# A change to a kernel

A Trainium2 kernel in raw Bass. Each change is traced through the code before it is run; then its result is given, and at the end why.

## The inputs

From the reference program:

~~~python
kernel_name = 'mk_seq_postln_d1_jaxref_r4_702da6'
_drawn_inputs = setup_inputs
def setup_inputs(seed: int=0):
    np.random.seed(seed)
    _w = jnp.asarray
    def _L0_attn_setup():
        import jax, jax.numpy as jnp
        import numpy as np
        B, T, D = (4, 512, 256)
        def ste_sign(x):
            return jax.lax.stop_gradient(jnp.sign(x) - x) + x
        key = jax.random.key(seed)
        kx, kq, kk, kv = jax.random.split(key, 4)
        return {'x': jax.random.normal(kx, (B, T, D), dtype=jnp.float32), 'bv_q': jax.random.normal(kq, (D,), dtype=jnp.float32) * 0.02, 'bv_k': jax.random.normal(kk, (D,), dtype=jnp.float32) * 0.02, 'bv_v': jax.random.normal(kv, (D,), dtype=jnp.float32) * 0.02}
    _L0_attn_in = _L0_attn_setup()
    def _L0_ffn_setup():
        import math
        import jax, jax.numpy as jnp
        import numpy as np
        CAPACITY_FACTOR = 1.25
        key = jax.random.key(seed)
        ks = jax.random.split(key, 5)
        B, S, H, F, E = (4, 1024, 256, 256, 32)
        scale_in = 1.0 / math.sqrt(H)
        scale_mid = 1.0 / math.sqrt(F)
        return {'x': jax.random.normal(ks[0], (B, S, H), dtype=jnp.float32), 'w_router': jax.random.normal(ks[1], (H, E), dtype=jnp.float32) * scale_in, 'w_gate': jax.random.normal(ks[2], (E, H, F), dtype=jnp.float32) * scale_in, 'w_up': jax.random.normal(ks[3], (E, H, F), dtype=jnp.float32) * scale_in, 'w_down': jax.random.normal(ks[4], (E, F, H), dtype=jnp.float32) * scale_mid}
    _L0_ffn_in = _L0_ffn_setup()
    _d = {'L0_attn_x': _L0_attn_in['x'], 'L0_attn_bv_q': _L0_attn_in['bv_q'], 'L0_attn_bv_k': _L0_attn_in['bv_k'], 'L0_attn_bv_v': _L0_attn_in['bv_v'], 'L0_ffn_w_router': _L0_ffn_in['w_router'], 'L0_ffn_w_gate': _L0_ffn_in['w_gate'], 'L0_ffn_w_up': _L0_ffn_in['w_up'], 'L0_ffn_w_down': _L0_ffn_in['w_down']}
    _x0 = _d['L0_attn_x']
    _d['L0_attn_x'] = jax.random.normal(jax.random.fold_in(jax.random.key(seed), 1), (4, 2048, 256), dtype=_x0.dtype)
    del _x0
    return _d
def setup_inputs(seed=0):
    import zlib
    import numpy as np
    out = dict(_drawn_inputs(seed))
    spreads = {}
    factors = {}
    for name, (base, spread) in spreads.items():
        noise = np.random.default_rng([zlib.crc32(name.encode()), seed]).standard_normal(out[name].shape)
        drawn = base * np.exp(spread * noise) if base else spread * noise
        out[name] = jnp.asarray(drawn.astype(out[name].dtype))
    for name, factor in factors.items():
        out[name] = (out[name] * factor).astype(out[name].dtype)
    return out
~~~

## The kernel

This version passes the check below. Parts that the changes do not touch are left out, as marked.

~~~python
from contextlib import ExitStack
import numpy as np
import concourse.bass as bass
from concourse import mybir
ALU = mybir.AluOpType
ACT = mybir.ActivationFunctionType
AX_X = mybir.AxisListType.X
F32 = mybir.dt.float32
F32R = mybir.dt.float32r
BF16 = mybir.dt.bfloat16
U32 = mybir.dt.uint32
P = 128
EPS = 1e-5
MASKED = -30000.0
SKIP = 65536.0
NOBODY = 1 << 20
# ... lines 17 to 37 stand in the diff
    NT = B * T // P
    NG = T // GQ
    DC, FC = D // P, F // P
    N_TOK = B * T
    CAP = -(-5 * N_TOK // (4 * E))
    ROW = D + 2
    CT = -(-CAP // P)
# ... lines 45 to 49 left out
    STEPS = [(g, j) for g in range(NG) for j in range(GT * g + GT)]
    OFF = [0, 4, 12, 24]
    NS = len(STEPS)
    END = [OFF[g] + GT * g + GT for g in range(NG)]
# ... lines 54 to 59 left out
    with ExitStack() as ctx:
        def sb(name, shape, dt):
            return ctx.enter_context(nc.sbuf_tensor(name, shape, dt))
        def sem(name):
            return ctx.enter_context(nc.semaphore(name))
        ps = ctx.enter_context(nc.psum_tensor("ps", [P, 8, 512], F32))
        ident = sb("ident", [P, P], F32)
        identb = sb("identb", [P, P], BF16)
        tri = sb("tri", [P, P], BF16)
        onesb = sb("onesb", [P, P], BF16)
        maskb = sb("maskb", [P, P], BF16)
        iota_e = sb("iota_e", [P, GT, E], F32)
# ... lines 72 to 79 stand in the diff
        v_hl = sb("v_hl", [P, 2, T // P, D], F32R)
        sgn = sb("sgn", [P, GT, D], BF16)
        q_t = sb("q_t", [P, DC, T], BF16)
# ... lines 83 to 91 stand in the diff
        alone = sb("alone", [P, 2, GT, D], F32)
        x1_t = sb("x1_t", [P, DC, GQ], F32)
        lg = sb("lg", [P, GT, E], F32)
# ... lines 95 to 97 left out
        hot = sb("hot", [P, GT, E], BF16)
        below = sb("below", [P, GT, E], F32)
        sg = sb("sg", [P, 2, GT, E], F32)
        quot = sb("quot", [P, GT, E], F32)
# ... lines 102 to 108 left out
        r_flat = hl_ring[:, :, :, :].rearrange("p a r t -> p (a r t)")
        XN = DC * CAP
        x_h, x_l = (r_flat[:, n * 2 * XN:(n + 1) * 2 * XN].rearrange("p (s k t) -> p s k t", s=2, t=CAP)
                    for n in range(2))
        a_flat = a_ring[:, :, :].rearrange("p r t -> p (r t)")
        HN = FC * CAP
        act_s = a_flat[:, 0:HN].rearrange("p (k t) -> p k t", k=FC)
# ... lines 116 to 122 stand in the diff
        ids = sb("ids", [P, U, CT], U32)
        o_s = alone[:, :, 0:CT, :]
        x_in = [sem(f"x_in{q}") for q in range(NG)]
        small_in = sem("small_in")
        zero_step = sem("zero_step")
        zero_out = sem("zero_out")
        consts = sem("consts")
        consts_step = sem("consts_step")
# ... lines 131 to 136 stand in the diff
        qt_ready = sem("qt_ready")
        kt_ready = sem("kt_ready")
        scores_ready = sem("scores_ready")
        a_ready = sem("a_ready")
# ... lines 141 to 148 stand in the diff
        rstd_step = sem("rstd_step")
        x1_ready = sem("x1_ready")
        x1_turned = sem("x1_turned")
        x1t_ready = sem("x1t_ready")
        logits_done = sem("logits_done")
        lg_ready = sem("lg_ready")
# ... lines 155 to 157 left out
        sg_ready = sem("sg_ready")
        counts_done = sem("counts_done")
        pos_read = sem("pos_read")
        seen_ready = sem("seen_ready")
        gate_step = sem("gate_step")
# ... lines 163 to 189 left out
        def atleast(eng, s, value, settle=False):
            if isinstance(value, int) and value <= 0:
                return
            if settle and not isinstance(value, int):
                value = eng.to_reg(value)
                eng.wait_ge(consts, 9)
            eng.wait_ge(s, value)
        block = ctx.enter_context(nc.Block())
        M0, M1 = 6, 7
# ... lines 199 to 201 left out
        @block.sync
        def _(sp):
            def load_x(b, q):
# ... lines 205 to 213 stand in the diff
            sp.wait_ge(zero_step, 3)
            zrows = buf_rows.rearrange("(n p r) w -> n p (r w)", p=P, r=ZR)
            for n in range(SLOTS // (P * ZR)):
                sp.dma_start(zrows[n], zero).then_inc(zero_out, 16)
            def store_alone(G, par):
                atleast(sp, alone_ready, G + 1)
                dst = out_rows[bass.ds(G * GQ, GQ), :].rearrange("(i p) d -> p i d", p=P)
                sp.dma_start(dst, alone[:, par, :, :]).then_inc(alone_out[par], 16)
            with sp.Fori(1, B) as b:
                for q in range(NG):
                    sp.wait_ge(v_ready, (b - 1) * NG + q + 1)
                    sp.wait_ge(sgn_ready, (b - 1) * NG + q + 1)
                    load_x(b, q)
                    store_alone((b - 1) * NG + q, q % 2)
            def load_raw(e, s):
                for n, w in enumerate((w_gate, w_up, w_down)):
                    sp.dma_start(raw[:, s, 2 * n:2 * n + 2, :],
                                 w[e].rearrange("(c p) f -> p c f", p=P)).then_inc(raw_in[s], 16)
            def load_xs(e, s):
                rows = buf_rows[bass.ds(e * CAP, CAP), :]
                sp.dma_start(xs[:, s, 0:CFULL, :],
                             rows[0:CFULL * P, :].rearrange("(i p) w -> p i w", p=P)).then_inc(xs_in[s], 16)
# ... lines 236 to 242 stand in the diff
            for par in range(2):
                sp.wait_ge(scattered[par], 16 * GT * B * NG // 2)
            for e in range(U):
                load_xs(e, e)
            with sp.Fori(0, (E - U) // U) as R:
                for i in range(U):
                    e = R * U + i
                    sp.wait_ge(z_step, (e + 1) * CT)
                    sp.wait_ge(ids_ready, e + 1)
                    load_xs(e + U, i)
                    sp.wait_ge(wh_ready, e + 1)
                    sp.wait_ge(wl_ready, e + 1)
                    sp.wait_ge(y_done, (e + 1) * CT)
                    load_raw(e + U, i)
            for par in range(2):
                sp.wait_ge(alone_out[par], 16 * B * NG // 2)
        @block.gpsimd
        def _(pool):
            g_ = nc.gpsimd
            g_.memset(zero, 0.0).then_inc(zero_step, 1)
# ... lines 263 to 265 left out
            g_.memset(ident[:, :], 0.0).then_inc(consts_step, 1)
            g_.memset(identb[:, :], 0.0).then_inc(consts_step, 1)
            g_.memset(tri[:, :], 1.0).then_inc(consts_step, 1)
            g_.memset(maskb[:, :], 0.0).then_inc(consts_step, 1)
            g_.memset(onesb[:, :], 1.0).then_inc(consts, 1)
            g_.memset(mhalf[:, :], -0.5).then_inc(consts, 1)
            g_.memset(mone[:, :], -1.0).then_inc(consts, 1)
            pool.wait_ge(consts_step, 4)
            for m in (ident, identb):
                g_.affine_select(out=m[:, :], in_=m[:, :], compare_op=ALU.not_equal, fill=1.0, base=0,
                                 pattern=[[-1, P]], channel_multiplier=1).then_inc(consts, 1)
            g_.affine_select(out=tri[:, :], in_=tri[:, :], compare_op=ALU.is_ge, fill=0.0, base=0,
                             pattern=[[1, P]], channel_multiplier=-1).then_inc(consts, 1)
            g_.affine_select(out=maskb[:, :], in_=maskb[:, :], compare_op=ALU.is_ge, fill=MASKED, base=0,
                             pattern=[[1, P]], channel_multiplier=-1).then_inc(consts, 1)
            g_.iota(iota_e[:, :, :], pattern=[[0, GT], [1, E]], base=0, channel_multiplier=0,
# ... lines 282 to 292 stand in the diff
                atleast(pool, alone_ready, G, settle=True)
                base = G * RN
                atleast(pool, x1_ready, G * GT, settle=True)
                var = mv[:, :, 1]
                g_.tensor_scalar(small[:, 0, :], var, EPS, None, ALU.add).then_inc(rstd_step, 1)
                atleast(pool, rstd_step, base + 1, settle=True)
                g_.tensor_tensor(small[:, 1, :], small[:, 0, :], mhalf[:, :], ALU.pow).then_inc(rstd_step, 1)
                atleast(pool, rstd_step, base + 2, settle=True)
                g_.tensor_tensor(small[:, 2, :], var, small[:, 1, :], ALU.mult).then_inc(rstd_step, 1)
                atleast(pool, rstd_step, base + 3, settle=True)
                g_.tensor_tensor(small[:, 3, :], small[:, 2, :], small[:, 1, :], ALU.mult).then_inc(rstd_step, 1)
                atleast(pool, rstd_step, base + 4, settle=True)
                g_.tensor_scalar(small[:, 4, :], small[:, 3, :], EPS / 4, None, ALU.add).then_inc(rstd_step, 1)
                atleast(pool, rstd_step, base + 5, settle=True)
                g_.tensor_tensor(small[:, 5, :], small[:, 4, :], mhalf[:, :], ALU.pow).then_inc(rstd_step, 1)
            def rows_alone(G, half, par):
                atleast(pool, rstd_step, G * RN + RN, settle=True)
                atleast(pool, x1_ready, (G + 1) * GT, settle=True)
                atleast(pool, alone_out[par], half * 16, settle=True)
                g_.tensor_tensor(alone[:, par, :, :], xrow[:, par, :, 0:D],
                                 small[:, 5, :].unsqueeze(2).broadcast_to([P, GT, D]), ALU.mult)\
                    .then_inc(alone_ready, 1)
                g_.tensor_copy(xrow[:, par, :, D + 1].bitcast(U32), tok[:, :]).then_inc(tok_step, 1)
                atleast(pool, tok_step, G * 2 + 1, settle=True)
                g_.tensor_scalar(tok[:, :], tok[:, :], float(GQ), None, ALU.add).then_inc(tok_step, 1)
                atleast(pool, tok_step, G * 2 + 2, settle=True)
            def scatter(G, par):
                atleast(pool, gate_ready, G + 1, settle=True)
                atleast(pool, slot_ready, G + 1, settle=True)
                for i in range(GT):
                    g_.indirect_dma_start(
                        out=buf_rows, out_offset=bass.IndirectOffsetOnAxis(ap=slot[:, par, i:i + 1], axis=0),
                        in_=xrow[:, par, i, :], in_offset=None, bounds_check=SLOTS - 1,
                        oob_is_err=False).then_inc(scattered[par], 16)
# ... lines 327 to 363 stand in the diff
                if n // 2 > 1 or not isinstance(R, int) or R > 0:
                    atleast(pool, os_out[p], 16 * CT * (R * (U // 2) + n // 2 - 1), settle=True)
                for t, rows in ((slice(0, CFULL), P), (slice(CFULL, CT), CREST)):
                    g_.tensor_copy(ids[0:rows, n % U, t], xs[0:rows, n % U, t, D + 1].bitcast(U32))\
                        .then_inc(ids_half, 1)
                atleast(pool, ids_half, 2 * e + 2, settle=True)
                pool.sem_inc(ids_ready, 1)
            def second_rstd(R, n):
                e, p = R * U + n, n % 2
                atleast(pool, zmv_ready, (e + 1) * CT, settle=True)
                g_.tensor_scalar(zrs[:, p, 0, :], zmv[:, p, :, 1], EPS / 4, None, ALU.add).then_inc(zr_step, 1)
                g_.tensor_tensor(zrs[:, p, 3, :], zmv[:, p, :, 0], mone[:, 0:CT], ALU.mult).then_inc(zr_step, 1)
# ... lines 376 to 394 left out
            for par in range(2):
                pool.wait_ge(alone_out[par], 16 * B * NG // 2)
# ... lines 397 to 415 left out
            for par in range(2):
                pool.wait_ge(os_out[par], 16 * CT * E // 2)
        @block.scalar
        def _(act):
# ... lines 420 to 437 stand in the diff
                act.wait_ge(scores_ready, n + 1)
                atleast(act, al_ready, n - RING + 1)
                atleast(act, pv_done, n - RING + 1)
                r = k % RING
                s_.activation(a_ring[:, r, lo:GQ], ps[:, k % 2, lo:GQ], ACT.Sigmoid, scale=0.25)\
# ... lines 443 to 455 stand in the diff
                for c in range(DC):
                    s_.activation(x1_t[:, c, :], ps[:, M0 + c, :], ACT.Copy).then_inc(x1t_ready, 1)
            def gates(G):
                act.wait_ge(below_ready, G + 1)
                atleast(act, gate_ready, G)
                s_.activation(sg[:, 0, :, :], below[:, :, :], ACT.Sigmoid).then_inc(sg_ready, 1)
                s_.activation(sg[:, 1, :, :], below[:, :, :], ACT.Sigmoid, scale=-1.0).then_inc(sg_ready, 1)
            def high_weights(R, n):
# ... lines 464 to 467 left out
                s_.activation(w_h[:, p, :, :], raw[:, s, 0:4, :], ACT.Copy).then_inc(wh_ready, 1)
            def batch(b, first, last):
                for k in range(NS + 1):
                    if k < NS:
                        weights(b, k)
                    for g in (3, 0, 1, 2):
# ... lines 474 to 505 stand in the diff
                e, p = R * U + n, n % 2
                act.wait_ge(xs_turned, e + 1)
                atleast(act, gu_done, FC * (e - 1))
                atleast(act, xl_ready, e - 1)
                s_.activation(x_h[:, p, :, :], ps[:, 0:DC, 0:CAP], ACT.Copy).then_inc(xh_ready, 1)
            def silu(R, n, f):
# ... lines 512 to 514 left out
                s_.activation(act_s[:, f, :], ps[:, 2 + 2 * f, 0:CAP], ACT.Silu).then_inc(silu_ready, 1)
# ... lines 516 to 533 left out
            for par in range(2):
                act.wait_ge(alone_out[par], 16 * B * NG // 2)
# ... lines 536 to 547 left out
        def _(pe):
            mm = nc.tensor.matmul
            def scores(b, k):
# ... lines 551 to 556 stand in the diff
                diag = j >= GT * g
                for c in range(DC):
                    last = mm(o, k_t[:, c, j * P:(j + 1) * P], q_t[:, c, g * GQ + lo:(g + 1) * GQ],
                              start=(c == 0), stop=(c == DC - 1 and not diag))
                if diag:
                    last = mm(ps[:, k % 2, lo:lo + P], identb[:, :], maskb[:, :], start=False, stop=True)
                last.then_inc(scores_ready, 1)
            def values(b, k):
                g, j, lo = cols(k)
                n = b * NS + k
# ... lines 567 to 583 stand in the diff
                pe.wait_ge(sgn_ready, n + 1)
                o = ps[:, M1, :].bitcast(BF16).rearrange("p (c t) -> p c t", c=DC)
                for c in range(DC):
                    for i in range(GT):
# ... lines 588 to 601 stand in the diff
                    for c in range(DC):
                        last = nc.tensor.transpose(ps[:, M0 + c, i * P:(i + 1) * P],
                                                   xrow[:, par, i, c * P:(c + 1) * P], ident[:, :])
                last.then_inc(x1_turned, 1)
            def router(G):
                pe.wait_ge(x1t_ready, DC * (G + 1))
                for i in range(GT):
                    for c in range(DC):
                        last = mm(ps[:, M0, i * E:(i + 1) * E], x1_t[:, c, i * P:(i + 1) * P], w_r[:, c, :],
                                  start=(c == 0), stop=(c == DC - 1))
                last.then_inc(logits_done, 1)
            def counts(G):
# ... lines 614 to 620 stand in the diff
                    last = mm(o, onesb[:, :], seen[:, :], start=False, stop=True)
                last.then_inc(counts_done, 1)
            def batch(b, first, last):
                for k in range(NS):
                    if k + 2 < NS:
                        scores(b, k + 2)
                    elif not last:
                        scores(b + 1, k + 2 - NS)
                    values(b, k)
                    for g in (3, 0, 1, 2):
# ... lines 631 to 646 stand in the diff
                        if k == ROUTE[g]:
                            router(G)
                        if k == COUNT[g]:
                            counts(G)
# ... lines 651 to 658 stand in the diff
            turn_signs(0, 0)
            pe.wait_ge(qt_ready, 1)
            turn_signs(0, 1)
            scores(0, 0)
            scores(0, 1)
            batch(0, True, False)
            with pe.Fori(1, B - 1) as b:
# ... lines 666 to 675 stand in the diff
            def turn_x(R, n):
                e, s = R * U + n, n % U
                pe.wait_ge(xs_in[s], 32 * (R + n // U + 1))
                atleast(pe, xh_ready, e)
                atleast(pe, xl_ready, e)
                for c in range(DC):
# ... lines 682 to 721 left out
            pe.wait_ge(lg_ready, B * NG)
            pe.wait_ge(pos_read, B * NG)
# ... lines 724 to 734 left out
        def _(dve):
            v_ = nc.vector
            dve.wait_ge(bsgn_ready, 1)
            v_.tensor_tensor(qk_sgn[:, :], bsgn[:, 0, :], bsgn[:, 1, :], ALU.mult).then_inc(qksgn_ready, 1)
# ... lines 739 to 754 stand in the diff
                r = k % RING
                dve.wait_ge(a_ready, n + 1)
                dve.wait_ge(ah_ready, n + 1)
# ... lines 758 to 783 stand in the diff
                base = G * SN
                if part == 0:
                    dve.wait_ge(logits_done, G + 1)
                    v_.tensor_copy(lg[:, :, :], ps[:, M0, 0:GT * E].rearrange("p (i e) -> p i e", e=E))\
                        .then_inc(lg_ready, 1)
                    atleast(dve, lg_ready, G + 1, settle=True)
                    for i in range(GT):
                        v_.max(top[:, i, :], lg[:, i, :]).then_inc(route_step, 1)
                    dve.wait_ge(route_step, base + 4)
                    atleast(dve, sg_ready, 2 * G)
                    v_.tensor_tensor(below[:, :, :], lg[:, :, :], top[:, :, 0:1].broadcast_to([P, GT, E]),
                                     ALU.subtract).then_inc(below_ready, 1)
                    return
                atleast(dve, route_step, base + 4, settle=True)
                for i in range(GT):
                    v_.max_index(topi[:, i, :], top[:, i, :], lg[:, i, :]).then_inc(route_step, 1)
                dve.wait_ge(route_step, base + 8)
                v_.tensor_copy(topf[:, :], topi[:, :, 0]).then_inc(route_step, 1)
                dve.wait_ge(route_step, base + 9)
                v_.tensor_tensor(hot[:, :, :], iota_e[:, :, :],
                                 topf[:, :].unsqueeze(2).broadcast_to([P, GT, E]), ALU.is_equal)\
                    .then_inc(hot_ready, 1)
            def place(G, par):
# ... lines 807 to 813 stand in the diff
                dve.wait_ge(pos_read, G + 1)
                v_.tensor_reduce(rt[:, 0, :], pm[:, :, :], AX_X, ALU.add).then_inc(route_step, 1)
                dve.wait_ge(route_step, base + 1)
                v_.tensor_tensor(seen[:, :], seen[:, :], hots[:, :], ALU.add).then_inc(seen_ready, 1)
                dve.wait_ge(route_step, base + 2)
                v_.tensor_scalar(rt[:, 1, :], rt[:, 0, :], CAP + 0.5, SKIP, ALU.is_gt, ALU.mult)\
                    .then_inc(route_step, 1)
                v_.scalar_tensor_tensor(out=rt[:, 2, :], in0=topf[:, :], scalar=float(CAP), in1=rt[:, 0, :],
                                        op0=ALU.mult, op1=ALU.add).then_inc(route_step, 1)
# ... lines 823 to 833 stand in the diff
                v_.reciprocal(rt[:, 4, :], rt[:, 3, :]).then_inc(gate_step, 1)
                dve.wait_ge(gate_step, 4 * G + 4)
                v_.tensor_scalar(xrow[:, par, :, D], rt[:, 4, :], 0.5, None, ALU.mult).then_inc(gate_ready, 1)
            def low_weights(R, n):
                e, s, p = R * U + n, n % U, n % 2
                dve.wait_ge(wh_ready, e + 1)
                v_.tensor_tensor(w_l[:, p, :, :], raw[:, s, 0:4, :], w_h[:, p, :, :].bitcast(F32),
                                 ALU.subtract).then_inc(wl_ready, 1)
            def batch(b, first, last):
                for k in range(NS + 1):
                    if k < NS:
                        low(b, k)
                    for g in (3, 0, 1, 2):
                        if g == 3 and first:
# ... lines 848 to 886 stand in the diff
                e, p = R * U + n, n % 2
                dve.wait_ge(xh_ready, e + 1)
                atleast(dve, gu_done, FC * (e - 1))
                v_.tensor_tensor(x_l[:, p, :, :], ps[:, 0:DC, 0:CAP], x_h[:, p, :, :].bitcast(F32),
                                 ALU.subtract).then_inc(xl_ready, 1)
# ... lines 892 to 897 left out
            def combine(R, n):
# ... lines 899 to 901 left out
                for t in range(CT):
                    rows = P if t < CFULL else CREST
                    dve.wait_ge(y_done, e * CT + min(CT, t // 2 * 2 + 2))
                    v_.scalar_tensor_tensor(out=z[0:rows, p, t, :],
                                            in0=ps[0:rows, 6 + t // 2, (t % 2) * D:(t % 2 + 1) * D],
                                            scalar=xs[0:rows, s, t, D:D + 1], in1=xs[0:rows, s, t, 0:D],
                                            op0=ALU.mult, op1=ALU.add).then_inc(z_step, 1)
                for t in range(CT):
                    rows = P if t < CFULL else CREST
                    dve.wait_ge(z_step, e * CT + t + 1)
                    v_.bn_stats(zst[0:rows, t, :], z[0:rows, p, t, :]).then_inc(zst_step, 1)
                atleast(dve, zrs_ready, e - 1, settle=True)
                for t in range(CT):
                    rows = P if t < CFULL else CREST
                    atleast(dve, zst_step, e * CT + t + 1, settle=True)
                    v_.bn_aggr(zmv[0:rows, p, t, :], zst[0:rows, t, :]).then_inc(zmv_ready, 1)
# ... lines 918 to 957 left out
~~~

## The check

Each version is built for the chip and then run in the instruction-level simulator with its race detector on. The run must end, and the outputs must be finite and agree with the reference within bounds. A version can fail by a data race, a semaphore race, a deadlock, NaN or inf, wrong values, a read of memory that it has not written, or a refusal by the build. The simulator fills memory that was never written with NaN and refuses most reads of bytes that still belong to an earlier tile. The race detector takes semaphore waits and drains, with what follows from them, as order. Queue order serves between TensorE's matmuls and transposes, except in the row-tile case below; on another engine it does not order a compute instruction's write after an earlier compute instruction's read, whatever the distance. It also counts as data races, when nothing orders them, two engines on one PSUM bank and 32-partition quadrant, reads included; two matmuls from different row tiles of one tiling mode into one bank and quadrant; and two Pool instructions in which different Q7 cores both read or both write the same 16 partitions, the cores being counted from each operand's start partition. A wait on an engine's compute instruction covers its earlier compute instructions. Most reads of SBUF or PSUM bytes last written under another tensor's name are refused, padding included.

## Change 1, to the kernel above

~~~diff
--- before.py
+++ after.py
@@ -17,21 +17,22 @@
 GT = 4
 GQ = GT * P
 RING = 4
-SCALE = {3: 1, 0: 5, 1: 14, 2: 26}
-BACK = {3: 2, 0: 6, 1: 20, 2: 30}
-SUM = {3: 3, 0: 7, 1: 21, 2: 31}
-STATS = {3: 4, 0: 8, 1: 22, 2: 32}
-NORM = {3: 7, 0: 11, 1: 25, 2: 35}
-TURN = {3: 8, 0: 15, 1: 25, 2: 35}
-COPY = {3: 10, 0: 17, 1: 27, 2: 37}
-ROUTE = {3: 10, 0: 17, 1: 27, 2: 37}
-PICK = {3: 11, 0: 18, 1: 28, 2: 38}
-COUNT = {3: 12, 0: 19, 1: 29, 2: 39}
-PLACE = {3: 13, 0: 20, 1: 30, 2: 40}
-GATE = {3: 14, 0: 21, 1: 31, 2: 40}
-PREP = {2: 4, 3: 13, 0: 31, 1: 33}
-QK = {q: k + 1 for q, k in PREP.items()}
-VHIGH = {q: k + 1 for q, k in PREP.items()}
+SUM = {0: (2, 3, 4, 5), 1: (10, 11, 12, 13), 2: (22, 23, 24, 25), 3: (38, 39, 40, 40)}
+STATS = {3: 1, 0: 6, 1: 15, 2: 26}
+NORM = {3: 4, 0: 12, 1: 20, 2: 28}
+TURN = {3: 4, 0: 12, 1: 20, 2: 28}
+COPY = {3: 6, 0: 14, 1: 22, 2: 30}
+ROUTE = {3: 6, 0: 14, 1: 22, 2: 30}
+PICK = {3: 8, 0: 16, 1: 24, 2: 32}
+COUNT = {3: 9, 0: 17, 1: 25, 2: 33}
+EXPS = {3: 9, 0: 17, 1: 25, 2: 33}
+PLACE = {3: 11, 0: 19, 1: 27, 2: 35}
+GATE = {3: (14, 15), 0: (18, 21), 1: (26, 29), 2: (34, 36)}
+SIGN = {2: 0, 3: 13, 0: 29, 1: 34}
+PREP = {2: 1, 3: 15, 0: 31, 1: 35}
+QUERY = {2: 3, 3: 18, 0: 33, 1: 37}
+KEY = {2: 4, 3: 19, 0: 35, 1: 38}
+VHIGH = {2: 11, 3: 24, 0: 32, 1: 36}
 def kernel_body(nc, x, bv_q, bv_k, bv_v, w_router, w_gate, w_up, w_down, out):
     B, T, D = x.shape
     E, _, F = w_gate.shape
@@ -72,8 +73,9 @@
         tok = sb("tok", [P, GT], U32)
         mhalf = sb("mhalf", [P, GT], F32)
         mone = sb("mone", [P, GT], F32)
-        bvec = sb("bvec", [P, 3, DC], F32)
-        bsgn = sb("bsgn", [P, 3, DC], F32)
+        bvec = sb("bvec", [P, 2, DC], F32)
+        bsgn = sb("bsgn", [P, 2, DC], F32)
+        bv_row = sb("bv_row", [P, D], F32)
         qk_sgn = sb("qk_sgn", [P, DC], F32)
         w_r = sb("w_r", [P, DC, E], F32)
         xall = sb("xall", [P, NT, D], F32)
@@ -83,9 +85,8 @@
         k_t = sb("k_t", [P, DC, T], BF16)
         a_ring = sb("a_ring", [P, RING, GQ], F32)
         hl_ring = sb("hl_ring", [P, 2, RING, GQ], F32R)
-        o_t = sb("o_t", [P, 2, DC, GQ], F32)
-        res = sb("res", [P, GT, D], F32)
-        stats = sb("stats", [P, GT, 6], F32)
+        res_even = sb("res", [P, GT, D], F32)
+        stats = sb("stats", [P, 2, GT, 6], F32)
         mv = sb("mv", [P, GT, 2], F32)
         small = sb("small", [P, 8, GT], F32)
         xrow = sb("xrow", [P, 2, GT, ROW], F32)
@@ -116,7 +117,11 @@
         act_h = a_flat[:, HN:3 * HN].rearrange("p (s k t) -> p s k t", s=2, t=CAP)
         xs = sb("xs", [P, U, CT, ROW], F32)
         zero = xs[:, 0, :, :].rearrange("p a w -> p (a w)")[:, 0:ZR * ROW]
-        z = o_t[:, :, :, :].rearrange("p a c t -> p a (c t)")[:, :, 0:CT * D].rearrange("p a (t d) -> p a t d", d=D)
+        RO = CT * ROW
+        res_odd = xs[:, :, :, :].rearrange("p s t w -> p (s t w)")[:, RO:RO + GT * D].rearrange("p (i d) -> p i d", d=D)
+        res = (res_even, res_odd)
+        z = sb("z", [P, 2, CT, D], F32)
+        v_f32 = z[:, :, :, :].rearrange("p a t d -> p (a t) d")[:, 0:GT, :]
         zst = sb("zst", [P, CT, 6], F32)
         zmv = sb("zmv", [P, 2, CT, 2], F32)
         zrs = sb("zrs", [P, 2, 4, CT], F32)
@@ -131,6 +136,7 @@
         bsgn_ready = sem("bsgn_ready")
         qksgn_ready = sem("qksgn_ready")
         sgn_ready = sem("sgn_ready")
+        vs_ready = sem("vs_ready")
         vh_ready = sem("vh_ready")
         v_ready = sem("v_ready")
         sgn_turned = sem("sgn_turned")
@@ -141,8 +147,6 @@
         ah_ready = sem("ah_ready")
         al_ready = sem("al_ready")
         pv_done = sem("pv_done")
-        ot_ready = sem("ot_ready")
-        back_done = sem("back_done")
         res_ready = sem("res_ready")
         stats_step = sem("stats_step")
         mv_ready = sem("mv_ready")
@@ -205,9 +209,10 @@
                 src = x[b, q * GQ:(q + 1) * GQ, :].rearrange("(i p) d -> p i d", p=P)
                 sp.dma_start(xall[:, bass.ds(b * (T // P) + GT * q, GT), :], src).then_inc(x_in[q], 16)
             load_x(0, 0)
-            for n, v in enumerate((bv_q, bv_k, bv_v)):
+            for n, v in enumerate((bv_q, bv_k)):
                 sp.dma_start(bvec[:, n, :], v.rearrange("(c p) -> p c", p=P),
                              allow_slow_non_contiguous=True).then_inc(small_in, 16)
+            sp.dma_start(bv_row[:, :], bv_v.partition_broadcast(P)).then_inc(small_in, 16)
             sp.dma_start(w_r[:, :, :], w_router.rearrange("(c p) e -> p c e", p=P)).then_inc(small_in, 16)
             for q in range(1, NG):
                 load_x(0, q)
@@ -236,7 +241,7 @@
                 sp.dma_start(xs[0:CREST, s, CFULL, :], rows[CFULL * P:CAP, :]).then_inc(xs_in[s], 16)
             last = (B - 1) * NG
             for s in range(U):
-                sp.wait_ge(res_ready, (6 * s + 5) // GT + 1)
+                sp.wait_ge(res_ready, 6 * (s + 1))
                 load_raw(s, s)
             for q in range(NG):
                 store_alone(last + q, q % 2)
@@ -282,11 +287,16 @@
                     allow_small_or_imprecise_dtypes=True).then_inc(consts, 1)
             g_.iota(tok[:, :], pattern=[[P, GT]], base=0, channel_multiplier=1,
                     allow_small_or_imprecise_dtypes=True).then_inc(consts, 1)
+            def values_signed(b, q):
+                atleast(pool, x_in[q], (b + 1) * 16, settle=True)
+                atleast(pool, v_ready, b * NG + q, settle=True)
+                g_.tensor_tensor(v_f32, xall[:, bass.ds(b * (T // P) + GT * q, GT), :],
+                                 bv_row[:, :].unsqueeze(1).broadcast_to([P, GT, D]), ALU.mult).then_inc(vs_ready, 1)
             def values_low(b, q):
                 sl = slice(GT * q, GT * q + GT)
                 atleast(pool, vh_ready, b * NG + q + 1, settle=True)
-                g_.tensor_tensor(v_hl[:, 1, sl, :], xall[:, bass.ds(b * (T // P) + GT * q, GT), :],
-                                 v_hl[:, 0, sl, :].bitcast(F32), ALU.subtract).then_inc(v_ready, 1)
+                g_.tensor_tensor(v_hl[:, 1, sl, :], v_f32, v_hl[:, 0, sl, :].bitcast(F32), ALU.subtract)\
+                    .then_inc(v_ready, 1)
             RN = 6
             def rstd(G, par):
                 atleast(pool, mv_ready, (G + 1) * GT, settle=True)
@@ -327,37 +337,42 @@
             def batch(b, first, last):
                 n = b * NG
                 if not first:
-                    scatter(n - 2, 0)
                     rstd(n - 1, 1)
-                values_low(b, 2)
-                if not first:
                     rows_alone(n - 1, 2 * b - 1, 1)
                 rstd(n, 0)
+                values_signed(b, 2)
+                values_low(b, 2)
+                rows_alone(n, 2 * b, 0)
                 if not first:
                     scatter(n - 1, 1)
-                rows_alone(n, 2 * b, 0)
-                values_low(b, 3)
+                rstd(n + 1, 1)
+                values_signed(b, 3)
                 if first:
                     pool.wait_ge(zero_out, 16 * (SLOTS // (P * ZR)))
+                rows_alone(n + 1, 2 * b, 1)
                 scatter(n, 0)
-                rstd(n + 1, 1)
-                rows_alone(n + 1, 2 * b, 1)
+                rstd(n + 2, 0)
+                values_low(b, 3)
+                rows_alone(n + 2, 2 * b + 1, 0)
                 scatter(n + 1, 1)
-                rstd(n + 2, 0)
                 if not last:
+                    values_signed(b + 1, 0)
                     values_low(b + 1, 0)
-                rows_alone(n + 2, 2 * b + 1, 0)
+                    values_signed(b + 1, 1)
+                scatter(n + 2, 0)
                 if not last:
                     values_low(b + 1, 1)
+            pool.wait_ge(consts, 9)
+            pool.wait_ge(bsgn_ready, 2)
+            values_signed(0, 0)
             values_low(0, 0)
+            values_signed(0, 1)
             values_low(0, 1)
-            pool.wait_ge(consts, 9)
             batch(0, True, False)
             with pool.Fori(1, B - 1) as b:
                 batch(b, False, False)
             batch(B - 1, False, True)
             last = (B - 1) * NG
-            scatter(last + 2, 0)
             def numbers(R, n):
                 e, p = R * U + n, n % 2
                 atleast(pool, xs_in[n % U], 32 * (R + n // U + 1), settle=True)
@@ -420,18 +435,23 @@
             s_ = nc.scalar
             act.wait_ge(small_in, 64)
             s_.activation(bsgn[:, :, :], bvec[:, :, :], ACT.Sign).then_inc(bsgn_ready, 1)
-            act.wait_ge(bsgn_ready, 1)
+            s_.activation(bv_row[:, :], bv_row[:, :], ACT.Sign).then_inc(bsgn_ready, 1)
+            act.wait_ge(bsgn_ready, 2)
             def signs(b, q):
                 act.wait_ge(x_in[q], (b + 1) * 16)
                 atleast(act, sgn_turned, b * NG + q)
                 s_.activation(sgn[:, :, :], xall[:, bass.ds(b * (T // P) + GT * q, GT), :], ACT.Sign)\
                     .then_inc(sgn_ready, 1)
             def values_high(b, q):
-                atleast(act, x_in[q], (b + 1) * 16, settle=True)
+                act.wait_ge(vs_ready, b * NG + q + 1)
                 atleast(act, pv_done, (b - 1) * NS + OFF[3] + GT * q + GT)
-                atleast(act, v_ready, (b - 1) * NG + q + 1, settle=True)
-                s_.activation(v_hl[:, 0, GT * q:GT * q + GT, :],
-                              xall[:, bass.ds(b * (T // P) + GT * q, GT), :], ACT.Copy).then_inc(vh_ready, 1)
+                s_.activation(v_hl[:, 0, GT * q:GT * q + GT, :], v_f32, ACT.Copy).then_inc(vh_ready, 1)
+            def keys(b, q):
+                n = b * NG + q
+                act.wait_ge(qt_ready, n + 1)
+                for c in range(DC):
+                    s_.activation(k_t[:, c, q * GQ:(q + 1) * GQ], q_t[:, c, q * GQ:(q + 1) * GQ], ACT.Copy,
+                                  scale=qk_sgn[:, c:c + 1]).then_inc(kt_ready, 1)
             def weights(b, k):
                 g, j, lo = cols(k)
                 n = b * NS + k
@@ -443,13 +463,6 @@
                     .then_inc(a_ready, 1)
                 s_.activation(hl_ring[:, 0, r, lo:GQ], ps[:, k % 2, lo:GQ], ACT.Sigmoid, scale=0.25)\
                     .then_inc(ah_ready, 1)
-            def scale_out(b, g):
-                G = b * NG + g
-                act.wait_ge(pv_done, b * NS + END[g])
-                atleast(act, back_done, G - 1)
-                for c in range(DC):
-                    s_.activation(o_t[:, g % 2, c, :], ps[:, 2 + 2 * (g % 2) + c, :], ACT.Copy,
-                                  scale=bsgn[:, 2, c:c + 1]).then_inc(ot_ready, 1)
             def copy_x1t(G):
                 act.wait_ge(x1_turned, G + 1)
                 atleast(act, logits_done, G)
@@ -474,32 +487,34 @@
                         if g == 3 and first:
                             continue
                         bb = b - 1 if g == 3 else b
-                        if k == SCALE[g]:
-                            scale_out(bb, g)
                         if k == COPY[g]:
                             copy_x1t(bb * NG + g)
-                        if k == PLACE[g]:
+                        if k == EXPS[g]:
                             gates(bb * NG + g)
                     for q in range(NG):
                         if q < 2 and last:
                             continue
                         bb = b + 1 if q < 2 else b
-                        if k == PREP[q]:
+                        if k == SIGN[q]:
                             signs(bb, q)
+                        if k == KEY[q]:
+                            keys(bb, q)
                         if k == VHIGH[q]:
                             values_high(bb, q)
                     if last and k in (NS - 4, NS - 2):
                         act.wait_ge(pv_done, (B - 1) * NS + OFF[3] + 2 * GT)
                         high_weights(0, (k - NS + 4) // 2)
             signs(0, 0)
+            act.wait_ge(qksgn_ready, 1)
+            keys(0, 0)
+            signs(0, 1)
+            keys(0, 1)
             values_high(0, 0)
-            signs(0, 1)
             values_high(0, 1)
             batch(0, True, False)
             with act.Fori(1, B - 1) as b:
                 batch(b, False, False)
             batch(B - 1, False, True)
-            scale_out(B - 1, 3)
             copy_x1t(B * NG - 1)
             gates(B * NG - 1)
             def high_x(R, n):
@@ -551,6 +566,7 @@
                 g, j, lo = cols(k)
                 n = b * NS + k
                 if j == 0:
+                    pe.wait_ge(qt_ready, b * NG + g + 1)
                     pe.wait_ge(kt_ready, DC * (b * NG + g + 1))
                 atleast(pe, ah_ready, n - 1)
                 o = ps[:, k % 2, lo:GQ]
@@ -567,17 +583,17 @@
                 r = k % RING
                 if j == 0:
                     atleast(pe, v_ready, b * NG + g + 1)
-                    atleast(pe, ot_ready, DC * (b * NG + g - 1))
                 pe.wait_ge(ah_ready, n + 1)
                 pe.wait_ge(al_ready, n + 1)
-                for c in range(DC):
-                    o = ps[:, 2 + 2 * (g % 2) + c, lo:GQ]
-                    vh = v_hl[:, 0, j, c * P:(c + 1) * P]
-                    vl = v_hl[:, 1, j, c * P:(c + 1) * P]
-                    end = j == GT * g + GT - 1
-                    mm(o, vh, hl_ring[:, 0, r, lo:GQ], start=(j == 0), stop=False)
-                    mm(o, vh, hl_ring[:, 1, r, lo:GQ], start=False, stop=False)
-                    last = mm(o, vl, hl_ring[:, 0, r, lo:GQ], start=False, stop=end)
+                for i in range(lo // P, GT):
+                    if j == 0:
+                        atleast(pe, res_ready, (b * NG + g - 1) * GT + i + 1)
+                    o = ps[:, 2 + i, 0:D]
+                    ah = hl_ring[:, 0, r, i * P:(i + 1) * P]
+                    al = hl_ring[:, 1, r, i * P:(i + 1) * P]
+                    mm(o, ah, v_hl[:, 0, j, :], start=(j == 0), stop=False)
+                    mm(o, ah, v_hl[:, 1, j, :], start=False, stop=False)
+                    last = mm(o, al, v_hl[:, 0, j, :], start=False, stop=(j == GT * g + i))
                 last.then_inc(pv_done, 1)
             def turn_signs(b, q):
                 n = b * NG + q
@@ -588,14 +604,6 @@
                         last = nc.tensor.transpose(o[:, c, i * P:(i + 1) * P], sgn[:, i, c * P:(c + 1) * P],
                                                    identb[:, :])
                 last.then_inc(sgn_turned, 1)
-            def back(G, par):
-                pe.wait_ge(ot_ready, DC * (G + 1))
-                o = ps[:, M0:M1 + 1, :].rearrange("p a (i d) -> p (a i) d", d=D)
-                for i in range(GT):
-                    for c in range(DC):
-                        last = nc.tensor.transpose(o[:, i, c * P:(c + 1) * P],
-                                                   o_t[:, par, c, i * P:(i + 1) * P], ident[:, :])
-                last.then_inc(back_done, 1)
             def turn_x1(G, par):
                 pe.wait_ge(x1_ready, (G + 1) * GT)
                 for i in range(GT):
@@ -614,7 +622,7 @@
                 pe.wait_ge(hot_ready, G + 1)
                 pe.wait_ge(seen_ready, G + 1)
                 for i in range(GT):
-                    o = ps[:, M1, i * E:(i + 1) * E]
+                    o = ps[:, M0, i * E:(i + 1) * E]
                     mm(o, tri[:, :], hot[:, i, :], start=True, stop=False)
                     for h in range(i):
                         mm(o, onesb[:, :], hot[:, h, :], start=False, stop=False)
@@ -631,16 +639,10 @@
                         if g == 3 and first:
                             continue
                         G = (b - 1 if g == 3 else b) * NG + g
-                        prepared = b * NG + 2 + sum(PREP[q] < k for q in (2, 3, 0, 1))
-                        if last:
-                            prepared = min(prepared, B * NG)
-                        if k == BACK[g]:
-                            atleast(pe, lg_ready, G - (1 if g == 0 else 0))
-                            atleast(pe, pos_read, G - (1 if g == 0 else 0))
-                            pe.wait_ge(qt_ready, prepared)
-                            back(G, g % 2)
                         if k == TURN[g]:
-                            pe.wait_ge(res_ready, G + (2 if g == 3 else 1))
+                            prepared = b * NG + 2 + sum(PREP[q] < k for q in (2, 3, 0, 1))
+                            if last:
+                                prepared = min(prepared, B * NG)
                             atleast(pe, pos_read, G)
                             pe.wait_ge(qt_ready, prepared)
                             turn_x1(G, g % 2)
@@ -651,8 +653,6 @@
                     for q in range(NG):
                         if k == PREP[q] and not (q < 2 and last):
                             bb = b + 1 if q < 2 else b
-                            atleast(pe, res_ready, b * NG + {2: 0, 3: 1, 0: 3, 1: 3}[q])
-                            atleast(pe, pos_read, b * NG + {2: -1, 3: 0, 0: 2, 1: 2}[q])
                             atleast(pe, qt_ready, bb * NG + q)
                             turn_signs(bb, q)
             pe.wait_ge(consts, 9)
@@ -666,10 +666,7 @@
                 batch(b, False, False)
             batch(B - 1, False, True)
             G = B * NG - 1
-            pe.wait_ge(lg_ready, G)
             pe.wait_ge(pos_read, G)
-            back(G, 1)
-            pe.wait_ge(res_ready, G + 1)
             turn_x1(G, 1)
             router(G)
             counts(G)
@@ -739,16 +736,11 @@
             v_.memset(seen[:, :], 0.0).then_inc(seen_ready, 1)
             dve.wait_ge(qksgn_ready, 1)
             dve.wait_ge(consts, 9)
-            def queries_keys(b, q):
+            def queries(b, q):
                 n = b * NG + q
                 dve.wait_ge(sgn_turned, n + 1)
                 o = ps[:, M1, :].bitcast(BF16).rearrange("p (c t) -> p c t", c=DC)
-                sl = slice(q * GQ, (q + 1) * GQ)
-                v_.tensor_copy(q_t[:, :, sl], o).then_inc(qt_ready, 1)
-                dve.wait_ge(qt_ready, n + 1)
-                for c in range(DC):
-                    v_.tensor_scalar(k_t[:, c, sl], q_t[:, c, sl], qk_sgn[:, c:c + 1], None, ALU.mult)\
-                        .then_inc(kt_ready, 1)
+                v_.tensor_copy(q_t[:, :, q * GQ:(q + 1) * GQ], o).then_inc(qt_ready, 1)
             def low(b, k):
                 g, j, lo = cols(k)
                 n = b * NS + k
@@ -758,26 +750,23 @@
                 atleast(dve, pv_done, n - RING + 1)
                 v_.tensor_tensor(hl_ring[:, 1, r, lo:GQ], a_ring[:, r, lo:GQ],
                                  hl_ring[:, 0, r, lo:GQ].bitcast(F32), ALU.subtract).then_inc(al_ready, 1)
-            def residual(G):
-                dve.wait_ge(back_done, G + 1)
-                atleast(dve, x1_ready, G * GT)
-                v_.tensor_tensor(res[:, :, :], ps[:, M0:M1 + 1, :].rearrange("p a (i d) -> p (a i) d", d=D),
-                                 xall[:, bass.ds(G * GT, GT), :], ALU.add).then_inc(res_ready, 1)
-            def statistics(G, part):
-                dve.wait_ge(res_ready, G + 1)
-                for i in ((0, 1, 2), (3,))[part]:
-                    v_.bn_stats(stats[:, i, :], res[:, i, :]).then_inc(stats_step, 1)
-                if part == 1:
-                    dve.wait_ge(stats_step, (G + 1) * GT)
-                    atleast(dve, rstd_step, G * 6, settle=True)
-                    for i in range(GT):
-                        v_.bn_aggr(mv[:, i, :], stats[:, i, :]).then_inc(mv_ready, 1)
+            def residual(G, i, done, par):
+                dve.wait_ge(pv_done, done)
+                v_.tensor_tensor(res[par][:, i, :], ps[:, 2 + i, 0:D], xall[:, G * GT + i, :], ALU.add)\
+                    .then_inc(res_ready, 1)
+                dve.wait_ge(res_ready, G * GT + i + 1)
+                v_.bn_stats(stats[:, par, i, :], res[par][:, i, :]).then_inc(stats_step, 1)
+            def statistics(G, par):
+                dve.wait_ge(stats_step, (G + 1) * GT)
+                atleast(dve, rstd_step, G * 6, settle=True)
+                for i in range(GT):
+                    v_.bn_aggr(mv[:, i, :], stats[:, par, i, :]).then_inc(mv_ready, 1)
             def normalise(G, turn, par):
                 dve.wait_ge(rstd_step, G * 6 + 2)
                 dve.wait_ge(mv_ready, (G + 1) * GT)
                 atleast(dve, scattered[par], turn * 16 * GT)
                 for i in range(GT):
-                    v_.tensor_scalar(xrow[:, par, i, 0:D], res[:, i, :], mv[:, i, 0:1], small[:, 1, i:i + 1],
+                    v_.tensor_scalar(xrow[:, par, i, 0:D], res[par][:, i, :], mv[:, i, 0:1], small[:, 1, i:i + 1],
                                      ALU.subtract, ALU.mult).then_inc(x1_ready, 1)
             SN = 13
             def pick(G, part):
@@ -807,7 +796,7 @@
                 base = G * SN + 9
                 dve.wait_ge(counts_done, G + 1)
                 v_.tensor_tensor(pm[:, :, :], hot[:, :, :],
-                                 ps[:, M1, 0:GT * E].rearrange("p (i e) -> p i e", e=E), ALU.mult)\
+                                 ps[:, M0, 0:GT * E].rearrange("p (i e) -> p i e", e=E), ALU.mult)\
                     .then_inc(pos_read, 1)
                 v_.tensor_reduce(hots[:, :], hot[:, :, :].rearrange("p i e -> p e i"), AX_X, ALU.add)\
                     .then_inc(route_step, 1)
@@ -823,11 +812,14 @@
                 dve.wait_ge(route_step, base + 4)
                 v_.scalar_tensor_tensor(out=slot[:, par, :], in0=rt[:, 2, :], scalar=-1.0, in1=rt[:, 1, :],
                                         op0=ALU.add, op1=ALU.add).then_inc(slot_ready, 1)
-            def gate(G, par):
-                dve.wait_ge(sg_ready, 2 * G + 2)
-                v_.reciprocal(quot[:, :, :], sg[:, 1, :, :]).then_inc(gate_step, 1)
-                dve.wait_ge(gate_step, 4 * G + 1)
-                v_.tensor_tensor(quot[:, :, :], quot[:, :, :], sg[:, 0, :, :], ALU.mult).then_inc(gate_step, 1)
+            def gate(G, par, part):
+                if part == 0:
+                    dve.wait_ge(sg_ready, 2 * G + 2)
+                    v_.reciprocal(quot[:, :, :], sg[:, 1, :, :]).then_inc(gate_step, 1)
+                    dve.wait_ge(gate_step, 4 * G + 1)
+                    v_.tensor_tensor(quot[:, :, :], quot[:, :, :], sg[:, 0, :, :], ALU.mult)\
+                        .then_inc(gate_step, 1)
+                    return
                 dve.wait_ge(gate_step, 4 * G + 2)
                 v_.tensor_reduce(rt[:, 3, :], quot[:, :, :], AX_X, ALU.add).then_inc(gate_step, 1)
                 dve.wait_ge(gate_step, 4 * G + 3)
@@ -848,39 +840,40 @@
                             continue
                         G = (b - 1 if g == 3 else b) * NG + g
                         turn = 2 * b + {3: -1, 0: 0, 1: 0, 2: 1}[g]
-                        if k == SUM[g]:
-                            residual(G)
-                        if k in (STATS[g], STATS[g] + 1):
-                            statistics(G, k - STATS[g])
+                        if k == STATS[g]:
+                            statistics(G, g % 2)
                         if k == NORM[g]:
                             normalise(G, turn, g % 2)
                         if k in (PICK[g], PICK[g] + 1):
                             pick(G, k - PICK[g])
                         if k == PLACE[g]:
                             place(G, g % 2)
-                        if k == GATE[g]:
-                            gate(G, g % 2)
+                        if k in GATE[g]:
+                            gate(G, g % 2, GATE[g].index(k))
+                    for g in range(NG):
+                        for i in range(GT):
+                            if k == SUM[g][i]:
+                                residual(b * NG + g, i, b * NS + END[g] - GT + i + 1, g % 2)
                     for q in range(NG):
-                        if k == QK[q] and not (q < 2 and last):
-                            queries_keys(b + 1 if q < 2 else b, q)
+                        if k == QUERY[q] and not (q < 2 and last):
+                            queries(b + 1 if q < 2 else b, q)
                 if last:
                     low_weights(0, 0)
                     low_weights(0, 1)
-            queries_keys(0, 0)
-            queries_keys(0, 1)
+            queries(0, 0)
+            queries(0, 1)
             batch(0, True, False)
             with dve.Fori(1, B - 1) as b:
                 batch(b, False, False)
             batch(B - 1, False, True)
             G = B * NG - 1
-            residual(G)
-            statistics(G, 0)
             statistics(G, 1)
             normalise(G, 2 * B - 1, 1)
             pick(G, 0)
             pick(G, 1)
             place(G, 1)
-            gate(G, 1)
+            gate(G, 1, 0)
+            gate(G, 1, 1)
             v_.memset(zmv[:, :, :, :], 0.0).then_inc(zmv_clear, 1)
             dve.wait_ge(zmv_clear, 1)
             def low_x(R, n):
~~~

### Trace

1. Hunks in order.
- Schedule tables: SCALE and BACK go, SUM is per tile, SIGN, QUERY, KEY, EXPS are new.
- `bvec`, `bsgn` shrink to 2 rows; new `bv_row` [P, D].
- `o_t` goes; `res_even`; `stats` gains a parity axis.
- `res_odd` is a view of `xs`; new `z`, with `v_f32` a view of it.
- `vs_ready` added; `ot_ready`, `back_done` removed.
- SP: broadcast DMA into `bv_row`; `load_raw` wait becomes `6 * (s + 1)`.
- Pool: `values_signed`, `values_low` reads `v_f32`, `batch` reordered.
- ACT: Sign on `bv_row`, `values_high` reads `v_f32`, new `keys`, `scale_out` removed.
- PE: `scores` waits `qt_ready`; `values` writes banks 2 to 5; `back` removed; `counts` moves to M0; PREP loses two waits.
- DVE: `queries`, per-tile `residual`, `statistics`, `place` on M0, `gate` split.

2. Numbers. B=4, T=2048, NG=4, NS=40, OFF=[0,4,12,24], END=[4,12,24,40], CAP=320, CT=3, ROW=258. `small_in` still receives 2+1+1 DMAs, 64, as ACT waits. `res_ready` now counts 4 per group, 16 per batch.

3. Banks after the change. Scores use 0 and 1, values 2 to 5. `turn_signs` writes M1 (bank 7) and `queries` reads it. `turn_x1` writes `ps[:, M0 + c, ...]` for c = 0, 1, so banks 6 and 7, and `copy_x1t` on ACT reads both. `router` and `counts` use bank 6. Bank 7 therefore still has two users.

4. Removed PREP waits: `atleast(pe, res_ready, ...)` and `atleast(pe, pos_read, ...)`. Only `qt_ready` remains. Is the write of bank 7 in `turn_signs` ordered after ACT's read in `copy_x1t`? PE steps: TURN 4, 12, 20, 28; ROUTE 6, 14, 22, 30; PREP 1, 15, 31, 35. `router` waits `pe.wait_ge(x1t_ready, DC * (G + 1))`. PREP 15 follows ROUTE 14, PREP 31 and 35 follow ROUTE 30, PREP 1 follows ROUTE 30 of the batch before. No PREP lies between a TURN and its ROUTE, so that wait closes it.

5. Reverse direction: `turn_x1` over bank 7 against `queries`. `prepared` at k=4 is b*4+2+1; at 12 also +3; at 20, +4; at 28, +4. The turns issued before these steps are the prologue's two plus PREP 1 (and 15), matching. QUERY steps are 3, 18, 33, 37, each before the TURN that needs it, so the wait can be met. Between PREP 31 and 35, `qt_ready >= (b+1)*4+1` is raised at QUERY 33.

6. Bank 6. `turn_x1(G)` waits `pos_read >= G`, covering `place(G-1)` and the earlier `lg` copy. `counts` waits `hot_ready >= G+1`; in `pick`, `atleast(dve, lg_ready, G + 1, settle=True)` precedes it, so the logits read is done. PLACE[2]=35 precedes TURN[3]=4 of the next batch.

7. Values banks. Tile i of group g last accumulates at j = 4g+i, where `stop` is set; at that step `lo // P` = i. `residual` waits `pv_done >= b*NS + END[g] - 4 + i + 1`: for g=0, i=0 this is 1, step 0. Later steps write only tiles above i, other banks. The next group waits `res_ready >= (G-1)*4+i+1` at j=0. For g=1, PE step 4 needs SUM[0] up to DVE step 5. DVE `low(5)` needs `a_ready >= 6`, from `scores(5)` issued at PE step 3, before `values(4)`. ACT `weights(5)` needs `pv_done >= 2`. For g=2: PE step 12 needs DVE step 13, where `low(13)` needs `scores(13)` from PE step 11. DVE step 12 holds `normalise(G=n)`, needing Pool `rstd(n)`, which needs STATS 6. No cycle shows.

8. Write-after-read on `res`. `residual(G+2)` writes `res[par]` that `normalise(G)` read. Same engine, so a wait is needed. Group 0: NORM 12, next even write at SUM[2]=22, waiting `pv_done >= 21`; PE ran `turn_x1` wait `x1_ready >= (G+1)*4` at step 12, so `values(20)` follows it. Group 1: NORM 20, write at 38: covered. Group 2: NORM 28, next write at step 2 of the next batch: covered. Group 3: NORM 4 of the next batch, write at SUM[1]=10 waiting `pv_done >= 9`; TURN[3]=4 precedes `values(8)`. All close.

9. `stats` and `mv`. `stats[:, par]` is read by `bn_aggr` before `normalise` waits `mv_ready`; the next write is two groups on. `mv` is rewritten in `statistics(G+1)` after `normalise(G)` read it. The wait is `rstd_step >= (G+1)*6`, which orders Pool's reads only. STATS[1]=15 against NORM[0]=12: `dve.wait_ge(stats_step, ...)` at step 15 waits on `bn_stats` from step 13, issued after `normalise` at 12; a wait covers earlier instructions. STATS[0]=6 waits on step 5's `bn_stats`, after NORM[3]=4. STATS[2]=26 covers 20, STATS[3]=1 covers 28. Closed.

10. `res_odd` spans `xs` elements 774 to 1798 per partition; `zero` lies within slot 0, below 774. `load_xs` follows `scattered` at full count, after the last `normalise`. U is left out; with U=2 `xs` would hold only 1548 elements, and this cannot be settled from the printed lines.

11. `v_f32`. `values_signed(n)` waits `v_ready >= n`, which follows `values_low(n-1)`, itself after `vh_ready`. `values_high` waits `vs_ready`. The dropped `v_ready` wait follows from `vs_ready`. The write of `v_hl[:, 0]` keeps its `pv_done` wait, and the low half follows it through `vh_ready`. `bv_row` is read after `pool.wait_ge(bsgn_ready, 2)`. The first expert write of `z` follows `y_done`, downstream of all values.

12. `keys` on ACT. It writes `k_t` columns of q. Previous readers are scores of group 3 with j = 4q to 4q+3, steps 24+4q to 27+4q. For q=0: `qt_ready` follows `turn_signs` at PE step 31, after `scores(33)` was issued; covered. For q=1 readers end at step 31, turn at 35. `q_t` for q=3 is written at 18, before group 3 starts at 24 (scores issued at 22, KEY 19). For q=2, KEY 4 precedes `scores(12)`. `queries` overwriting `q_t` after ACT's earlier `keys` read: PE waited `kt_ready` in `scores` before the later turn. `qk_sgn` is covered by `qksgn_ready`. A pointer scale with Copy is already used in the removed `scale_out`, and ACTIVATE takes a per-partition scale.

13. Gates. GATE[0]=(18,21): part 0 needs `sg_ready` from EXPS 17, needing `below_ready` from PICK 16. `gates(G)` waits `gate_ready >= G`: for G=n, GATE[3] ends at 15. `quot` rewritten at 18 after the reduce at 15, which `gate_step` waits covered. `xrow[..., D]` follows the `scattered` wait of `normalise`.

14. Pool order against ACT. `values_low(b,2)` needs VHIGH 11; `rows_alone(n)` needs NORM 12; `scatter(n-1)` needs GATE 15; `rstd(n+1)` serves NORM 20; `values_low(b,3)` needs VHIGH 24 and sits after `rstd(n+2)`, which needs STATS 26. But PE `values(24)` waits `v_ready >= b*4+4`, which comes from `values_low(b,3)`. `statistics(n+2)` is at DVE step 26, after `low(b, 26)`, which needs `a_ready` for step 26 and `pv_done >= 23`. `scores(26)` is issued at PE step 24 before `values(24)`; `weights(26)` needs `pv_done >= 23`. Both are met. SUM[2] ends at 25 with `pv_done >= 24`. So DVE reaches 26 without `values(24)`, and the cycle does not form. PICK[1] at 24 needs `router` at 22. `scatter(n+1)` serves nothing before 29; `values_high(b+1,0)` at 32 gets `values_signed` after GATE 29.

15. `load_raw` waits `res_ready >= 6(s+1)`: the definition of `raw` is left out; six tiles of `xall` per slot match the per-tile count.

16. Forecast: no fault was found in the printed lines. The riskiest new access is `turn_signs` into bank 7 without its two waits, closed by `pe.wait_ge(x1t_ready, DC * (G + 1))` in `router`. The version is expected to pass.

Verdict before the run: it passes the check (chance of passing: 66 in 100).

### Result

The version passed the check.

## Why change 1 passed

A near version failed with a data race:

~~~text
PsumBankConflict: PSUM bank conflict (core 0): Activation READ(ps) and the earlier DVE READ(ps) both use PSUM bank 7, partitions 0-31, and nothing orders them: the earlier instruction is DVE instruction #3 and engine Activation is only synchronized with DVE instructions through #1.
Prior Instruction I-5698 : DVE TensorCopy wait:S[sgn_turned]>=1 out=[dt.bfloat16@q_t_set:[[4096, 128], [2048, 2], [1, 512]]] in=[dt.bfloat16@ps_set+7168:[[8192, 128], [1, 1024]]]  update:S[qt_ready]++1
[cut]
~~~

From that version to this one (the hunks that bear on the fault; 14 others are left out):

~~~diff
--- before.py
+++ after.py
@@ -446,8 +449,7 @@
             def keys(b, q):
                 n = b * NG + q
-                act.wait_ge(sgn_turned, n + 1)
-                o = ps[:, M1, :].bitcast(BF16).rearrange("p (c t) -> p c t", c=DC)
+                act.wait_ge(qt_ready, n + 1)
                 for c in range(DC):
-                    s_.activation(k_t[:, c, q * GQ:(q + 1) * GQ], o[:, c, :], ACT.Copy,
+                    s_.activation(k_t[:, c, q * GQ:(q + 1) * GQ], q_t[:, c, q * GQ:(q + 1) * GQ], ACT.Copy,
                                   scale=qk_sgn[:, c:c + 1]).then_inc(kt_ready, 1)
             def weights(b, k):
@@ -643,5 +646,4 @@
                             atleast(pe, pos_read, G)
                             pe.wait_ge(qt_ready, prepared)
-                            pe.wait_ge(kt_ready, DC * prepared)
                             turn_x1(G, g % 2)
                         if k == ROUTE[g]:
@@ -653,10 +655,8 @@
                             bb = b + 1 if q < 2 else b
                             atleast(pe, qt_ready, bb * NG + q)
-                            atleast(pe, kt_ready, DC * (bb * NG + q))
                             turn_signs(bb, q)
             pe.wait_ge(consts, 9)
             turn_signs(0, 0)
             pe.wait_ge(qt_ready, 1)
-            pe.wait_ge(kt_ready, DC)
             turn_signs(0, 1)
             scores(0, 0)
~~~

The most fragile place is the move of the key scaling from VectorE to ScalarE. `turn_signs` leaves its output in bank 7 (`M1`), and both `q_t` and `k_t` are made from it.

In the near version `keys` waited `act.wait_ge(sgn_turned, n + 1)` and read `ps[:, M1, :]`. `queries` waits on the same semaphore and reads the same bank, so one increment released two engines with no order between them.

The message's prior instruction, I-5698, is the copy into `q_t` in `queries(0, 0)`: offset 7168 in bf16 is 14336 bytes, 7 × 2 KiB. The Activation read is cut off; it is likely `keys(0, 0)`.

The rule is in the message and in the Trainium skill, "PSUM — Partial Sum Buffer": two engines on one bank and quadrant collide even when both only read. The two sources agree.

Here `keys` waits `act.wait_ge(qt_ready, n + 1)` and reads `q_t` in SBUF, so VectorE alone reads the turned signs from PSUM. TensorE therefore no longer needs its `kt_ready` waits before rewriting bank 7; `qt_ready` is enough. ScalarE's one remaining read there, `copy_x1t`, follows `x1_turned`, and `turn_x1` in `batch` follows `pe.wait_ge(qt_ready, prepared)`; the last `turn_x1`, after the batches, has no such wait of its own, but `prepared` has already reached `B * NG` by then. Before the change, `queries_keys` was safe because VectorE did both jobs.

On a chip. No chip run of this version is shown, and a pass in the simulator leaves that open.

The trace in hindsight. Steps 3 to 5 and 12 decided it: `queries` is listed as the reader of the turned signs, and `keys` is traced through `qt_ready`. Step 12 used that wait only for overwrites of `k_t` and did not ask whether two engines could read bank 7 together. Step 16 ranked `turn_signs` as the riskiest access instead.

Four steps rested on left-out lines: step 7 on `cols` for `lo`, step 10 on `U`, step 11 on `y_done`, step 15 on `raw`. The pass settles that `res_odd` fits in `xs` and, in the simulator only, that `6 * (s + 1)` is enough.

To carry over. When work moves from one engine to another, list every engine that reads each PSUM bank it touches. Two readers released by the same producer semaphore are not ordered with each other, so check that one waits on the other or reads an SBUF copy.
